# A change to a kernel

A Trainium2 kernel in raw Bass. Each change is traced through the code before it is run; then its result is given, and at the end why.

## The inputs

From the reference program:

~~~python
kernel_name = 'mk_macaron_d2_jaxref_r8_6c8524'
~~~

The reference program's inputs, by name, type and shape:

~~~text
L0_attn_x: float32 [2, 512, 512]
L0_attn_w_attn: float32 [1536, 512]
L0_attn_w_proj: float32 [512, 512]
L0_attn_adapter_wte: float32 [10, 512]
L0_attn_gating: float32 [1]
L0_ffn_W: float32 [512, 512]
L0_ffn_b: float32 [512]
L0_ffn_A: float32 [512, 32]
L0_ffn_Bmat: float32 [32, 512]
L0_ffn_LiMEs: float32 [8, 32]
L1_attn_wq: float32 [4096, 512]
L1_attn_wk: float32 [1024, 512]
L1_attn_wv: float32 [1024, 512]
L1_attn_wo: float32 [512, 4096]
L1_ffn_gate_w: float32 [16, 512]
L1_ffn_w_gate_up: float32 [16, 256, 512]
L1_ffn_w_down: float32 [16, 512, 128]
L1_ffn_shared_w_gate_up: float32 [1024, 512]
L1_ffn_shared_w_down: float32 [512, 512]
~~~

## The kernel

This version passes the check below. Parts that the changes do not touch are left out, as marked.

~~~python
from contextlib import ExitStack
import numpy as np
import concourse.bass as bass
from concourse import mybir
F32 = mybir.dt.float32
F32R = mybir.dt.float32r
BF16 = mybir.dt.bfloat16
U32 = mybir.dt.uint32
ALU = mybir.AluOpType
ACT = mybir.ActivationFunctionType
AX = mybir.AxisListType.X
RMAX = bass.bass_isa.ReduceOp.max
P = 128
B, T, C = 2, 512, 512
NT = B * T // P
TB = T // P
KC = C // P
H0, HD0, AK = 32, 16, 10
GH = P // HD0
NG0 = H0 // GH
PAIRS = GH // 2
# ... lines 22 to 38 left out
    def sb(self, name, shape, dt=F32):
        return self.ctx.enter_context(self.nc.sbuf_tensor(f"{self.name}_{name}", shape, dt))
    def ps(self, name, shape, dt=F32):
        return self.ctx.enter_context(self.nc.psum_tensor(f"{self.name}_{name}", shape, dt))
    def sem(self, name):
        Stage.used.append(self.nc.alloc_semaphore(f"{self.name}_{name}"))
        return Stage.used[-1]
def wait(eng, sem, count):
    if not (isinstance(count, int) and count <= 0):
        eng.wait_ge(sem, count)
# ... lines 49 to 57 left out
def spread(ap, shape):
    return ap.unsqueeze(len(shape) - 1).broadcast_to(shape)
# ... lines 60 to 125 left out
def lime_ffn_stage(nc, env, dram, name):
    x, xhi, xlo, ident = env["x"], env["xhi"], env["xlo"], env["ident"]
    with ExitStack() as ctx:
# ... lines 129 to 134 left out
        peak, peaks, scale = s.sb("peak", [P, 4]), s.sb("peaks", [P, 4]), s.sb("scale", [P, 2])
# ... lines 136 to 142 left out
        bank = [s.ps(f"bank{n}", [P, 512]) for n in range(8)]
# ... lines 144 to 289 left out
def moe_stage(nc, env, dram, name):
    x, xhi, xlo, ident = env["x"], env["xhi"], env["xlo"], env["ident"]
    NC = KC * 2 * MI + C
    with ExitStack() as ctx:
# ... lines 294 to 319 left out
        with nc.Block() as block:
            @block.sync
            def _(sp):
# ... lines 323 to 326 left out
                with sp.Fori(0, last_pair) as i:
                    for slot in range(2):
                        wait(sp, wlo_ready[slot], i + 1)
                        sp.dma_start(raw[slot][:, :], dram["moe_w"][bass.ds(2 * i + 2 + slot, 1), :, :].rearrange("a p n -> p (a n)")).then_inc(loaded[slot], 16)
# ... lines 331 to 361 left out
            def _(act):
                def split_hi(slot, n, downs):
                    wait(act, loaded[slot], 16 * n + 16)
                    wait(act, down_ready, downs)
                    act.activation(whi[slot][:, :], raw[slot][:, :], ACT.Copy).then_inc(whi_ready[slot], 1)
                def body(i):
                    last = isinstance(i, int) and i == last_pair
                    for j, (slot, half) in enumerate(STEPS):
# ... lines 370 to 374 left out
                        act.activation(ahi[half][:, :], prod[half][:, :], ACT.Copy).then_inc(ahi_ready, 1)
# ... lines 376 to 382 left out
            def _(pool):
                def split_lo(slot, n):
                    wait(pool, whi_ready[slot], n + 1)
                    pool.tensor_tensor(wlo[slot][:, :], raw[slot][:, :], whi[slot][:, :], ALU.subtract).then_inc(wlo_ready[slot], 1)
# ... lines 387 to 390 left out
            def _(dve):
                def body(i):
                    def add(j):
                        slot, half = STEPS[j]
                        for t in range(TB):
# ... lines 396 to 398 left out
                            dve.scalar_tensor_tensor(out=x[:, tile, :], in0=down[t][:, :],
                                                     scalar=comb[:, tile, bass.ds(2 * i + slot, 1)], in1=x[:, tile, :],
                                                     op0=ALU.mult, op1=ALU.add).then_inc(added[t], 1)
                    for j, (slot, half) in enumerate(STEPS):
# ... lines 403 to 405 left out
                        dve.tensor_tensor(prod[half][:, :], sil[half][:, :], up[half][:, :], ALU.mult).then_inc(prod_ready[half], 1)
                        wait(dve, ahi_ready, 4 * i + j + 1)
                        dve.tensor_tensor(alo[half][:, :], prod[half][:, :], ahi[half][:, :], ALU.subtract).then_inc(alo_ready, 1)
# ... lines 409 to 412 left out
def router_stage(nc, env, dram, name, comb):
    xhi, xlo, ident = env["xhi"], env["xlo"], env["ident"]
    with ExitStack() as ctx:
# ... lines 416 to 421 left out
        one, two = s.sb("one", [P, NT, E1]), s.sb("two", [P, NT, E1])
        mx, sm, rs = s.sb("mx", [P, NT]), s.sb("sm", [P, NT]), s.sb("rs", [P, NT])
        top, at, atf = s.sb("top", [P, NT, 8]), s.sb("at", [P, NT, 8], U32), s.sb("atf", [P, NT, 8])
# ... lines 425 to 430 left out
        with nc.Block() as block:
# ... lines 432 to 451 left out
            def _(act):
                act.wait_ge(loaded, 32)
                act.activation(ghi[:, :, :], gw[:, :, :], ACT.Copy).then_inc(ghi_ready, 1)
                act.wait_ge(logit_ready, 1)
                act.activation(ex[:, :, :], lg[:, :, :], ACT.Exp).then_inc(exp_ready, 1)
            @block.vector
            def _(dve):
# ... lines 459 to 466 left out
                dve.tensor_tensor(glo[:, :, :], gw[:, :, :], ghi[:, :, :], ALU.subtract).then_inc(glo_ready, 1)
# ... lines 468 to 472 left out
                dve.tensor_tensor(lg[:, :, :], lp[:, :, :], spread(mx[:, :], [P, NT, E1]), ALU.subtract).then_inc(logit_ready, 1)
# ... lines 474 to 481 left out
                for t in range(NT):
                    dve.max_index(at[:, t, :], top[:, t, :], pr[:, t, :]).then_inc(route, 1)
# ... lines 484 to 495 left out
def gqa_stage(nc, env, dram, name):
    x, xhi, xlo, ident = env["x"], env["xhi"], env["xlo"], env["ident"]
    SCALE = float(D1) ** -0.5
    NU = B * G1
    with ExitStack() as ctx:
# ... lines 501 to 528 left out
        pthi_ready, ptlo_ready, out_ready = s.sem("pthi_ready"), s.sem("ptlo_ready"), s.sem("out_ready")
        ohi_ready, olo_ready = s.sem("ohi_ready"), s.sem("olo_ready")
# ... lines 531 to 535 left out
        def final(g):
            return isinstance(g, int) and g == LAST
# ... lines 538 to 543 left out
        def out_tile(u):
            at = (u - 5) % NU
            return at // TB, at % TB
        with nc.Block() as block:
            @block.sync
            def _(sp):
                for k in ("kv", "q", "o"):
                    sp.dma_start(raw[k][:, :], dram["gqa_" + k][0]).then_inc(loaded[k], 16)
                with sp.Fori(0, LAST) as g:
                    for k in ("kv", "q", "o"):
                        wait(sp, wlo_ready[k], pieces[k] * (g + 1))
                        sp.dma_start(raw[k][:, :], dram["gqa_" + k][bass.ds(g + 1, 1), :, :].rearrange("a p n -> p (a n)")).then_inc(loaded[k], 16)
            @block.tensor
            def _(pe):
# ... lines 558 to 576 left out
                def q_part(g, u, k):
                    b, head = divmod(u, G1)
                    if k == 0:
                        wait(pe, qlo_ready, NU * g + u)
# ... lines 581 to 586 left out
                def scores(g, u, t):
                    b, n = u // G1, 4 * u + t
                    if t == 0:
                        wait(pe, qlo_ready, NU * g + u + 1)
# ... lines 591 to 602 left out
                def values(g, u):
                    b = u // G1
                    wait(pe, ptlo_ready, QT * g + 4 * u + 4)
                    wait(pe, olo_ready, NU * g + u - 1)
                    if u % G1 == 0:
                        wait(pe, vlo_ready, 2 * g + b + 1)
                    for k in range(TB):
                        last = three_passes(pe, outp[u % 2][:, :], col(vhi, b * TB + k), col(vlo, b * TB + k),
                                            pthi[:, k, :], ptlo[:, k, :], k == 0, k == TB - 1)
                    last.then_inc(out_ready, 1)
                def out_projection(g, u):
                    b, t = out_tile(u)
                    of = g if u >= 5 else g - 1
                    wait(pe, olo_ready, NU * of + G1 * (b + 1))
# ... lines 617 to 686 left out
            def _(act):
                def split_hi(k, n, piece=0):
                    wait(act, loaded[k], 16 * n + 16)
                    w = parts[k] // pieces[k]
                    act.activation(col(whi[k], piece, w), col(raw[k], piece, w), ACT.Copy).then_inc(whi_ready[k], 1)
                def q_hi(g, u):
                    wait(act, q_ready, NU * g + u + 1)
                    act.activation(qhi[u % 2][:, :], qbank[:, :], ACT.Copy, scale=SCALE).then_inc(qhi_ready, 1)
                def k_hi(n, half):
                    wait(act, k_ready, n)
                    act.activation(col(khi, half, T), sbank[:, :], ACT.Copy).then_inc(khi_ready, 1)
                def v_copy(n):
                    wait(act, v_ready, n)
                    act.activation(vt[:, :], sbank[:, :], ACT.Copy).then_inc(v_copied, 1)
                def v_hi(n, half):
                    wait(act, vt_ready, n)
                    act.activation(col(vhi, half, T), sbank[:, :], ACT.Copy).then_inc(vhi_ready, 1)
                def turned_hi(g, u, t):
                    wait(act, turned_ready, QT * g + 4 * u + t + 1)
                    act.activation(pthi[:, :, t * P:(t + 1) * P], turned[t % 2][:, :].rearrange("p (k q) -> p k q", k=TB),
                                   ACT.Copy).then_inc(pthi_ready, 1)
                def out_hi(g, u):
                    wait(act, out_ready, NU * g + u + 1)
                    act.activation(ohi[:, u, :], outp[u % 2][:, :], ACT.Copy).then_inc(ohi_ready, 1)
# ... lines 711 to 761 left out
            def _(pool):
                def split_lo(k, n, piece=0):
                    wait(pool, whi_ready[k], pieces[k] * n + piece + 1)
                    w = parts[k] // pieces[k]
                    pool.tensor_tensor(col(wlo[k], piece, w), col(raw[k], piece, w), col(whi[k], piece, w),
                                       ALU.subtract).then_inc(wlo_ready[k], 1)
                def body(g):
                    for u in range(NU):
                        for t in range(TB):
                            slot = u % 2 * TB + t
                            wait(pool, rinv_ready, QT * g + 4 * u + t + 1)
                            pool.tensor_tensor(prob[u % 2][:, t, :], prob[u % 2][:, t, :],
                                               rinv[:, slot:slot + 1].broadcast_to([P, T]), ALU.mult).then_inc(norm_ready, 1)
# ... lines 775 to 786 left out
            def _(dve):
                def q_lo(g, u):
                    wait(dve, qhi_ready, NU * g + u + 1)
                    dve.scalar_tensor_tensor(out=qlo[u % 2][:, :], in0=qbank[:, :], scalar=SCALE, in1=qhi[u % 2][:, :],
                                             op0=ALU.mult, op1=ALU.subtract).then_inc(qlo_ready, 1)
                def k_lo(n, half):
                    wait(dve, khi_ready, n)
                    dve.tensor_tensor(col(klo, half, T), sbank[:, :], col(khi, half, T), ALU.subtract).then_inc(klo_ready, 1)
                def v_lo(n, half):
                    wait(dve, vhi_ready, n)
                    dve.tensor_tensor(col(vlo, half, T), sbank[:, :], col(vhi, half, T), ALU.subtract).then_inc(vlo_ready, 1)
                def turned_lo(g, u, t):
                    wait(dve, pthi_ready, QT * g + 4 * u + t + 1)
                    dve.tensor_tensor(ptlo[:, :, t * P:(t + 1) * P], turned[t % 2][:, :].rearrange("p (k q) -> p k q", k=TB),
                                      pthi[:, :, t * P:(t + 1) * P], ALU.subtract).then_inc(ptlo_ready, 1)
                def out_lo(g, u):
                    wait(dve, ohi_ready, NU * g + u + 1)
                    dve.tensor_tensor(olo[:, u, :], outp[u % 2][:, :], ohi[:, u, :], ALU.subtract).then_inc(olo_ready, 1)
# ... lines 805 to 808 left out
                def inverse(g, u, t):
                    slot = u % 2 * TB + t
                    wait(dve, exp_ready, QT * g + 4 * u + t + 1)
                    dve.reciprocal(rinv[:, slot:slot + 1], rsum[:, slot:slot + 1]).then_inc(rinv_ready, 1)
# ... lines 813 to 853 left out
def adapter_attention_stage(nc, env, dram, name):
    with ExitStack() as ctx:
        s = Stage(nc, ctx, name)
        q, k, v = (s.sb(n, [P, NG0 * B, TB, P]) for n in "qkv")
        ak, av = s.sb("ak", [GH * AK, NG0, P]), s.sb("av", [GH * AK, NG0, P])
# ... lines 859 to 861 left out
def qkv_block(nc, env, dram, name, q, k, v, ak, av):
    xhi, xlo = env["xhi"], env["xlo"]
    with ExitStack() as ctx:
# ... lines 865 to 878 left out
        half = HD0 // 2
# ... lines 880 to 882 left out
        with nc.Block() as block:
            @block.sync
            def _(sp):
                for c in range(2):
                    sp.dma_start(raw[c][:, :, :], dram["w_attn"][:, :, c * C:(c + 1) * C]).then_inc(loaded[c], 16)
# ... lines 888 to 890 left out
                sp.dma_start(raw[0][:, :, :], dram["w_attn"][:, :, 2 * C:3 * C]).then_inc(loaded[2], 16)
            @block.tensor
            def _(pe):
                rots = plains = 0
                for c in range(3):
# ... lines 896 to 899 left out
                    for t in range(NT + (c > 0)):
# ... lines 901 to 910 left out
                        else:
                            out, ready = plain[plains % 2], plain_ready
                            out = out[0:GH * AK, :] if adapter else out[:, :]
# ... lines 914 to 921 left out
            def _(act):
                def split(c, wait):
                    act.wait_ge(loaded[c], 16)
                    wait()
                    act.activation(whi[c % 2][:, :, :], raw[c % 2][:, :, :], ACT.Copy).then_inc(whi_ready, 1)
# ... lines 927 to 929 left out
                act.activation(pre_hi[:, :, :], pre[:, :, :], ACT.Copy).then_inc(pre_hi_ready, 1)
                split(2, lambda: act.wait_ge(rot_ready, NT))
                act.wait_ge(plain_ready, 1)
                act.activation(ak[:, :, :], plain[0][0:GH * AK, :].rearrange("p (g f) -> p g f", f=P), ACT.Copy).then_inc(plain_taken, 1)
                for t in range(NT):
                    act.wait_ge(plain_ready, t + 2)
                    act.activation(place(v, t), plain[(t + 1) % 2][:, :].rearrange("p (g f) -> p g f", f=P), ACT.Copy).then_inc(plain_taken, 1)
                act.wait_ge(plain_ready, NT + 2)
                act.activation(av[:, :, :], plain[(NT + 1) % 2][0:GH * AK, :].rearrange("p (g f) -> p g f", f=P), ACT.Copy)
            @block.gpsimd
            def _(pool):
                for n in range(2 * NT):
                    dst, t = (q, k)[n // NT], n % NT
                    pool.wait_ge(turned, 3 * (n + 1))
                    pool.tensor_tensor(place(dst, t), tc[n % 2][:, :, :].rearrange("p (g h) d -> p g (h d)", g=NG0),
                                       ts[n % 2][:, :, :].rearrange("p (g h) d -> p g (h d)", g=NG0), ALU.add).then_inc(summed, 1)
            @block.vector
            def _(dve):
                def split(c):
                    dve.wait_ge(whi_ready, c + 1)
                    dve.tensor_tensor(wlo[c % 2][:, :, :], raw[c % 2][:, :, :], whi[c % 2][:, :, :], ALU.subtract).then_inc(wlo_ready, 1)
# ... lines 951 to 953 left out
                dve.tensor_tensor(pre_lo[:, :, :], pre[:, :, :], pre_hi[:, :, :], ALU.subtract).then_inc(pre_lo_ready, 1)
                for n in range(2 * NT):
                    c, t = divmod(n, NT)
                    tt, bank = t % TB, rot[n % 4][:, :].rearrange("p (h d) -> p h d", d=HD0)
                    if n == NT:
                        split(2)
                    cos = rope[:, 2 * c, tt, :].unsqueeze(1).broadcast_to([P, H0, HD0])
                    sin = rope[:, 2 * c + 1, tt, :].unsqueeze(1).broadcast_to([P, H0, HD0])
# ... lines 962 to 964 left out
                    dve.tensor_tensor(tc[n % 2][:, :, :], bank, cos, ALU.mult).then_inc(turned, 1)
                    dve.tensor_tensor(ts[n % 2][:, :, 0:half], bank[:, :, half:HD0], sin[:, :, 0:half], ALU.mult).then_inc(turned, 1)
                    dve.tensor_tensor(ts[n % 2][:, :, half:HD0], bank[:, :, 0:half], sin[:, :, half:HD0], ALU.mult).then_inc(turned, 1)
def heads_block(nc, env, dram, name, q, k, v, ak, av):
    xhi, xlo, ident = env["xhi"], env["xlo"], env["ident"]
    NU = 2 * NG0 * B
    HU = GH // 2
    SL = 4
    XROW = 3 * HD0
# ... lines 974 to 976 left out
    NAG = TB * GH
    PLACE = [0, 2, 1, 3]
    with ExitStack() as ctx:
        s = Stage(nc, ctx, name)
        qe = [s.sb(f"qe{n}", [P, TB, 2, SL, HD0], F32R) for n in range(2)]
        ke = [s.sb(f"ke{n}", [P, TB, 2, SL, HD0], F32R) for n in range(2)]
        qt, kt = (s.sb(n, [P, 8, T], F32R) for n in ("qt", "kt"))
        slab_at = [4 * sum(WIDE[:kn]) for kn in range(TB)]
        slabs = s.sb("slabs", [P, 4 * sum(WIDE)])
        vz = [s.sb(f"vz{n}", [P, TB, GH, 32]) for n in range(2)]
        akt, akt_all = s.sb("akt", [P, PAIRS, 2 * AK], F32R), s.sb("akt_all", [P, NG0, PAIRS * 2 * AK], F32R)
        avb = s.sb("avb", [GH * AK, P])
        nmx = [s.sb(f"nmx{n}", [P, 2, TB]) for n in range(2)]
        nsp = [s.sb(f"nsp{n}", [P, 2, 2, TB], F32R) for n in range(2)]
# ... lines 991 to 997 stand in the diff
        dump = [s.sb(f"dump{n}", [P, T]) for n in range(2)]
        pairmask, headmask, gating = s.sb("pairmask", [P, 2 * AK]), s.sb("headmask", [GH * AK, P]), s.sb("gating", [P, 1])
        score = [s.ps(f"score{n}", [P, 512]) for n in range(2)]
        across = [s.ps(f"across{n}", [P, 512]) for n in range(3)]
        outp, prep, misc = s.ps("outp", [P, 512]), s.ps("prep", [P, 512]), s.ps("misc", [P, 512])
        c_loaded, cleared = s.sem("c_loaded"), s.sem("cleared")
        built, turned, copied = s.sem("built"), s.sem("turned"), s.sem("copied")
        score_ready, maxed, split_ready = s.sem("score_ready"), s.sem("maxed"), s.sem("split_ready")
        shift_ready, shift_copied = s.sem("shift_ready"), s.sem("shift_copied")
        shift_loaded = [s.sem(f"shift_loaded{n}") for n in range(2)]
# ... lines 1008 to 1014 stand in the diff
        NCONST = 4
        NCLEAR = 8
        ake = slabs[0:2 * AK, 0:NG0 * GH * SL * HD0].rearrange("p (n s d) -> p n s d", s=SL, d=HD0)
        def slab(kn):
            return slabs[:, slab_at[kn]:slab_at[kn] + 4 * WIDE[kn]].rearrange("p (h w) -> p h w", h=4)
        def rows(i):
            return slice(64 * i, 64 * i + 64)
        class Turn:
            def __init__(self, n):
                self.n = n
            def unit(self, d=0):
                return self.n + d
            def pair(self, d, ab):
                return 2 * (self.n + d) + ab
            def has(self, d=0):
                return 0 <= self.n + d < NU
            def slot(self, d, ab):
                return (self.n + d) % 4 * 2 + ab
            def half(self, d=0):
                return (self.n + d) % 2
            def group(self, d=0):
                return (self.n + d) // 2
            def buf(self, d=0):
                return (self.n + d) // 2 % 2
        def pipeline(turn):
            for n in range(-3, NU + 2):
                turn(Turn(n))
        with nc.Block() as block:
            @block.sync
            def _(sp):
                for tile, src in ((maskrow[:, T - P:T], "causal"), (pairmask[:, :], "pairmask"), (headmask[:, :], "headmask"), (gating[:, :], "gating")):
                    sp.dma_start(tile, dram[src]).then_inc(c_loaded, 16)
                def shift(u, d, ab):
                    m = u.pair(d, ab)
                    wait(sp, shift_copied, m + 1)
                    wait(sp, copied, 2 * m + 2)
                    for n in range(4):
                        at = 64 * (n // 2) + XROW + n % 2
                        sp.dma_start(qt[at:at + 1, u.slot(d, ab), :].bitcast(F32),
# ... lines 1054 to 1058 left out
                pipeline(turn)
            @block.tensor
            def _(pe):
                def turn_pair(u, d, ab, which):
                    m = u.pair(d, ab)
# ... lines 1064 to 1071 stand in the diff
                def scores(u, d, ab, use):
                    m, slot = u.pair(d, ab), u.slot(d, ab)
                    r, bank = rows(use % 2), score[use % 2]
                    if use == 0:
                        wait(pe, copied, 2 * m + 2)
                    wait(pe, maxed, 8 * m + MAXED[use - 2] if use >= 2 else 8 * m - 8 + MAXED[use + 4])
                    for t in ((0, 2), (3,), (1,))[use // 2]:
                        at = P if t == 2 else 0
                        last = pe.matmul(bank[:, at:at + (t + 1) * P], qt[r, slot, t * P:(t + 1) * P], kt[r, slot, 0:(t + 1) * P], start=True, stop=True)
                    last.then_inc(score_ready, 1)
# ... lines 1082 to 1088 stand in the diff
                    if two < 2:
                        wait(pe, shift_loaded[two], 64 * (u.unit() + 1))
                    w = WIDE[kn]
                    for n in range(2):
                        wait(pe, exp_ready, 12 * u.unit() + 2 * two + n - 2)
                        if kn < 2:
                            ab = two % 2
                            pe.matmul(across[(2 * two + n) % 3][:, 0:w], kt[rows(n), u.slot(0, ab), kn * P:(kn + 1) * P],
                                      qt[rows(n), u.slot(0, ab), kn * P:T], start=True, stop=True).then_inc(across_ready, 1)
                    if kn >= 2:
                        for ab in range(2):
                            for n in range(2):
                                last = pe.matmul(across[(2 * two + n) % 3][:, ab * w:ab * w + w], kt[rows(n), u.slot(0, ab), kn * P:(kn + 1) * P],
                                                 qt[rows(n), u.slot(0, ab), kn * P:T], start=True, stop=True)
                                if ab == 1:
                                    last.then_inc(across_ready, 1)
                def values(u, d, kn):
                    wait(pe, kept, 4 * u.unit(d) + kn + 1)
                    if kn == 0:
                        wait(pe, vz_ones, 2)
                        wait(pe, vz_built, u.group(d) + 1)
                        wait(pe, ot_copied, u.unit(d))
                    for h in range(HU):
                        last = pe.matmul(outp[32 * h:32 * h + 32, kn * P:T], vz[u.buf(d)][:, kn, u.half(d) * HU + h, :], slab(kn)[:, PLACE[h], :],
# ... lines 1113 to 1140 stand in the diff
                    last.then_inc(apt_ready, 1)
                def final(u):
                    n = u.group(-3)
                    wait(pe, normed, 2 * n + 2)
                    wait(pe, apt_copied, n + 1)
                    wait(pe, avb_built, n + 1)
                    pe.matmul(misc[:, :], avb[:, :], apt[:, :], start=True, stop=False)
                    for t in range(TB):
                        last = pe.matmul(misc[:, t * P:(t + 1) * P], ytok[:, t, :], ident[:, :], start=False, stop=t == TB - 1)
                    last.then_inc(out_ready, 1)
                def turn(u):
                    for two in range(6):
                        ab, use = ((1, 2 * two) if two < 3 else (0, 2 * two - 6))
                        d = 1 if two < 3 else 2
                        if u.has(d):
                            scores(u, d, ab, use)
                        if u.has():
                            crossed(u, two)
                        if u.has(d):
                            scores(u, d, ab, use + 1)
                        if two == 0:
                            if u.has(2):
# ... lines 1163 to 1195 stand in the diff
                                        ident[0:2 * AK, 0:2 * AK])
                last.then_inc(aket_ready, 1)
                wait(pe, akt_ready, 1)
                wait(pe, cleared, NCLEAR)
                pipeline(turn)
            @block.scalar
            def _(act):
                def turned_copy(u, d, ab, which):
                    m = u.pair(d, ab)
                    wait(act, turned, 2 * m + which + 1)
                    act.activation((qt, kt)[which][:, u.slot(d, ab), :], prep[:, :], ACT.Copy).then_inc(copied, 1)
                def shift_copy(u, ab):
                    m = u.pair(1, ab)
                    wait(act, shift_ready, m + 1)
                    wait(act, shift_loaded[ab], 64 * u.unit(1))
                    act.activation(xrow[ab][:, :], prep[0:16, 0:P], ACT.Copy, scale=-1.0).then_inc(shift_copied, 1)
                def exps(u, two):
                    kn = 0 if two < 2 else 1 if two < 4 else two - 2
                    wait(act, pv_done, 4 * u.unit(-1) + kn + 1)
                    w = WIDE[kn]
                    for n in range(2):
                        use = 2 * two + n
                        wait(act, across_ready, 12 * u.unit() + use + 1)
                        if kn < 2:
                            dst, src = slab(kn)[:, 2 * n + two % 2, :], across[use % 3][:, 0:w]
                        else:
                            dst, src = slab(kn)[:, 2 * n:2 * n + 2, :], across[use % 3][:, 0:2 * w].rearrange("p (h w) -> p h w", h=2)
                        act.activation(dst, src, ACT.Exp).then_inc(exp_ready, 1)
                def out_copy(u):
                    wait(act, pv_done, 4 * u.unit(-1) + 4)
                    wait(act, token_ready, u.unit(-1))
                    act.activation(ot[:, :], outp[:, :], ACT.Copy).then_inc(ot_copied, 1)
                def turn(u):
# ... lines 1229 to 1264 stand in the diff
                    act.activation(ake[:, :, slot, :].bitcast(F32R), src, ACT.Copy).then_inc(ake_step, 1)
                wait(act, akt_ready, 1)
                pipeline(turn)
            @block.gpsimd
            def _(pool):
                def expand(u, d, ab, which):
                    m, n = u.pair(d, ab), u.group(d)
                    h = (u.half(d) * HU + 2 * ab) * HD0
                    src = (q, k)[which][:, bass.ds(n, 1), :, h:h + 2 * HD0].rearrange("p a t (h d) -> p (a t) h d", d=HD0)
                    dst = (qe, ke)[which][ab]
                    wait(pool, turned, 2 * m - 3 + which)
                    for slot in ((0, 2), (0, 1))[which]:
                        pool.tensor_copy(dst[:, :, :, slot, :], src).then_inc(built, 1)
                    wait(pool, built, 6 * m + 3 * which + 1)
                    pool.tensor_tensor(dst[:, :, :, 1 + which, :], src, dst[:, :, :, 0, :].bitcast(F32), ALU.subtract).then_inc(built, 1)
                def split(u, ab):
# ... lines 1281 to 1285 left out
                    pool.tensor_tensor(nsp[ab][:, :, 1, :], nmx[ab][:, :, :], nsp[ab][:, :, 0, :].bitcast(F32), ALU.subtract).then_inc(split_ready, 1)
                def keep(u, d, kn):
                    wait(pool, exp_ready, 12 * u.unit(d) + ENDS[kn])
                    at = slab(kn)[:, :, 0:P]
                    pool.affine_select(at, at, [[0, 4], [1, P]], ALU.is_ge, 0.0, base=0, channel_multiplier=-1).then_inc(kept, 1)
                def value_tiles(u):
                    n = u.group(1)
                    wait(pool, pv_done, 8 * n - 8)
                    wait(pool, vz_ones, 2)
                    pool.tensor_copy(vz[u.buf(1)][:, :, :, 0:HD0], v[:, bass.ds(n, 1), :, :].rearrange("p a t (h d) -> p (a t) h d", d=HD0)).then_inc(vz_built, 1)
                def turn(u):
                    if u.has(-1):
                        keep(u, -1, 3)
                    if u.has(1):
                        split(u, 0)
                    if u.has(2):
                        expand(u, 2, 1, 0)
# ... lines 1303 to 1311 stand in the diff
                        split(u, 1)
                    if u.has(3):
                        expand(u, 3, 0, 0)
                    if u.has():
                        keep(u, 0, 1)
                    if u.has(3):
                        expand(u, 3, 0, 1)
                    if u.has():
                        keep(u, 0, 2)
                    if u.half() and u.has(1):
                        value_tiles(u)
# ... lines 1323 to 1332 stand in the diff
                for a in ke:
                    pool.memset(a[:, :, :, 3, 0:2].bitcast(F32), 1.0).then_inc(cleared, 1)
                for a in ke:
                    pool.memset(a[:, :, :, 3, 2:HD0].bitcast(F32), 0.0).then_inc(cleared, 1)
                pool.memset(ake[:, :, 3, :], 0.0).then_inc(cleared, 1)
                pool.memset(maskrow[:, 0:T - P], 0.0).then_inc(cleared, 1)
                for a in vz:
# ... lines 1340 to 1345 stand in the diff
                def maxes(u, d, ab, use):
                    m = u.pair(d, ab)
                    if use == 0:
                        wait(dve, split_ready, 2 * m - 2)
                    wait(dve, score_ready, 6 * m + use + 1)
                    for n, t in enumerate(((0, 2), (3,), (1,))[use // 2]):
                        at, w = P if t == 2 else 0, (t + 1) * P
                        done = 8 * m + (MAXED[use - 1] if use else 0) + n
                        wait(dve, maxed, done - 1)
# ... lines 1355 to 1387 stand in the diff
                        d = 1 if two < 3 else 2
# ... lines 1389 to 1408 stand in the diff
                dve.tensor_tensor(akt_all[:, :, :].rearrange("p g (a n) -> p (g a) n", n=2 * AK),
                                  misc[:, 0:NG0 * PAIRS * 2 * AK].rearrange("p (a n) -> p a n", n=2 * AK),
                                  pairmask[:, :].unsqueeze(1).broadcast_to([P, NG0 * PAIRS, 2 * AK]), ALU.mult).then_inc(akt_ready, 1)
                pipeline(turn)
def projection_block(nc, env, dram, name):
    x, xhi, xlo = env["x"], env["xhi"], env["xlo"]
    with ExitStack() as ctx:
        s = Stage(nc, ctx, name)
        raw, whi, wlo = s.sb("raw", [P, KC, C]), s.sb("whi", [P, KC, C], F32R), s.sb("wlo", [P, KC, C], F32R)
        bank = [s.ps(f"bank{n}", [P, C]) for n in range(4)]
        loaded, whi_ready, wlo_ready, out_ready, added = (s.sem(n) for n in ("loaded", "whi_ready", "wlo_ready", "out_ready", "added"))
        with nc.Block() as block:
# ... lines 1421 to 1424 left out
            def _(act):
                act.wait_ge(loaded, 16)
                act.activation(whi[:, :, :], raw[:, :, :], ACT.Copy).then_inc(whi_ready, 1)
            @block.tensor
            def _(pe):
                pe.wait_ge(wlo_ready, 1)
                for t in range(NT):
                    if t >= 4:
                        pe.wait_ge(added, t - 3)
                    tok = slice(t * P, (t + 1) * P)
# ... lines 1435 to 1437 left out
                    last.then_inc(out_ready, 1)
            @block.vector
            def _(dve):
                dve.wait_ge(whi_ready, 1)
                dve.tensor_tensor(wlo[:, :, :], raw[:, :, :], whi[:, :, :], ALU.subtract).then_inc(wlo_ready, 1)
                for t in range(NT):
                    dve.wait_ge(out_ready, t + 1)
# ... lines 1445 to 1454 left out
def macaron_kernel(nc, dram, out, stages=None):
    with ExitStack() as ctx:
        s = Stage(nc, ctx, "all")
        env = {"x": s.sb("x", [P, NT, C]), "ident": s.sb("ident", [P, P]),
# ... lines 1459 to 1468 left out
def constants():
    f = np.float32
    causal = np.where(np.arange(P)[None, :] <= np.arange(P)[:, None], f(0), f(-3e38)).astype(f)
    theta = (f(1) / f(10000.0) ** (np.arange(0, HD0, 2, dtype=f) / f(HD0))).astype(f)
    angle = np.outer(np.arange(T, dtype=f), theta).astype(f)
    angle = np.concatenate([angle, angle], 1).astype(np.float64)
    sign = np.where(np.arange(HD0) < HD0 // 2, -1.0, 1.0)
    cos, sin = np.cos(angle), np.sin(angle) * sign
    rope = np.stack([cos * 0.25, sin * 0.25, cos, sin]).astype(f).reshape(4, TB, P, HD0).transpose(2, 0, 1, 3)
    rows = np.arange(P)[:, None]
    return {
# ... lines 1480 to 1485 left out
        "pairmask": (rows // 64 == np.arange(2 * AK)[None, :] // AK).astype(f),
        "headmask": (np.arange(GH * AK)[:, None] // AK == np.arange(P)[None, :] // HD0).astype(f),
# ... lines 1488 to 1523 left out
~~~

## The check

Each version is built for the chip and then run in the instruction-level simulator with its race detector on. The run must end, and the outputs must be finite and agree with the reference within bounds. A version can fail by a data race, a semaphore race, a deadlock, NaN or inf, wrong values, a read of memory that it has not written, or a refusal by the build. The simulator fills memory that was never written with NaN and refuses most reads of bytes that still belong to an earlier tile.

## Change 1, to the kernel above

~~~diff
--- before.py
+++ after.py
@@ -991,7 +991,8 @@
         xrow = [s.sb(f"xrow{n}", [16, P], F32R) for n in range(2)]
         ot, ytok = s.sb("ot", [P, T]), s.sb("ytok", [P, TB, P])
         rinv = s.sb("rinv", [P, TB * HU])
-        amax, asum, ainv, ginv = (s.sb(n, [P, NAG]) for n in ("amax", "asum", "ainv", "ginv"))
+        amax, asum, ainv = (s.sb(n, [P, NAG]) for n in ("amax", "asum", "ainv"))
+        gatemask = s.sb("gatemask", [GH * AK, P])
         asub, aprob = (s.sb(n, [P, NAG, AK]) for n in ("asub", "aprob"))
         apt = s.sb("apt", [GH * AK, T])
         maskrow = s.sb("maskrow", [P, T])
@@ -1008,7 +1009,8 @@
         across_ready, exp_ready, kept, pv_done = s.sem("across_ready"), s.sem("exp_ready"), s.sem("kept"), s.sem("pv_done")
         vz_ones, vz_built, ot_copied, token_ready, inverted, normed = (s.sem(n) for n in ("vz_ones", "vz_built", "ot_copied", "token_ready", "inverted", "normed"))
         ake_step, aket_ready, akt_ready, akt_built, avb_built = (s.sem(n) for n in ("ake_step", "aket_ready", "akt_ready", "akt_built", "avb_built"))
-        ascore_ready, astep, asub_ready, aexp_ready, ginv_ready = (s.sem(n) for n in ("ascore_ready", "astep", "asub_ready", "aexp_ready", "ginv_ready"))
+        ascore_ready, astep, asub_ready, aexp_ready, inverse_ready = (s.sem(n) for n in ("ascore_ready", "astep", "asub_ready", "aexp_ready", "inverse_ready"))
+        gated = s.sem("gated")
         aprob_ready, apt_ready, apt_copied = s.sem("aprob_ready"), s.sem("apt_ready"), s.sem("apt_copied")
         out_ready, ohi_ready, olo_ready = s.sem("out_ready"), s.sem("ohi_ready"), s.sem("olo_ready")
         xh, xl = (a[:, :, :].rearrange("p k n -> p (k n)") for a in (xhi, xlo))
@@ -1064,8 +1066,8 @@
                     src = (qe, ke)[which][ab]
                     wait(pe, built, 6 * m + 3 + 3 * which)
                     wait(pe, copied, 2 * m + which)
-                    if which == 1:
-                        wait(pe, shift_copied, m - 1)
+                    if which == 0:
+                        wait(pe, shift_copied, m - 2)
                     for t in range(TB):
                         last = pe.transpose(prep[:, t * P:(t + 1) * P], src[:, t, :, :, :].rearrange("p h s d -> p (h s d)").bitcast(F32), ident[:, :])
                     last.then_inc(turned, 1)
@@ -1082,7 +1084,7 @@
                 def shift_turn(u, ab):
                     m = u.pair(1, ab)
                     wait(pe, split_ready, 2 * m + 2)
-                    wait(pe, copied, 2 * m + 5 if u.has(2) else 4 * NU)
+                    wait(pe, copied, 2 * m + 6 if u.has(2) else 4 * NU)
                     pe.transpose(prep[0:16, 0:P], nsp[ab][:, :, :, :].rearrange("p i s t -> p (i s t)").bitcast(F32), ident[:, :]).then_inc(shift_ready, 1)
                 def crossed(u, two):
                     kn = 0 if two < 2 else 1 if two < 4 else two - 2
@@ -1113,28 +1115,36 @@
                                          start=kn == 0, stop=kn == TB - 1)
                     last.then_inc(pv_done, 1)
                 def tokens(u):
-                    wait(pe, ot_copied, u.unit(-1) + 1)
-                    if u.half(-1):
-                        wait(pe, apt_copied, u.group(-1) + 1)
+                    n = u.unit(-2)
+                    wait(pe, ot_copied, n + 1)
+                    if u.half():
+                        wait(pe, asub_ready, (n + 3) // 2)
                     else:
-                        wait(pe, asub_ready, u.group(-1) + 1)
+                        wait(pe, ohi_ready, (n - 1) // 2)
+                        wait(pe, olo_ready, (n - 1) // 2)
+                    wait(pe, normed, n)
                     for t in range(TB):
                         last = pe.transpose(misc[:, t * P:(t + 1) * P], ot[:, t * P:(t + 1) * P], ident[:, :])
                     last.then_inc(token_ready, 1)
                 def adapter_scores(u):
                     n = u.group()
                     wait(pe, akt_built, n + 1)
-                    wait(pe, ohi_ready, n)
-                    wait(pe, olo_ready, n)
-                    for t in range(TB):
-                        for p in range(PAIRS):
-                            at = t * GH * AK + p * 2 * AK
-                            last = pe.matmul(misc[:, at:at + 2 * AK], qt[:, u.slot(p // 2 - 1, p % 2), t * P:(t + 1) * P], akt[:, p, :], start=True, stop=True)
-                    last.then_inc(ascore_ready, 1)
+                    wait(pe, apt_copied, n)
+                    wait(pe, normed, 2 * n - 1)
+                    for i in range(2):
+                        r = slice(64 * i, 64 * i + XROW)
+                        wait(pe, ascore_ready, 2 * n + i)
+                        for t in range(TB):
+                            for p in range(PAIRS):
+                                at = (t * GH + 2 * p + i) * AK
+                                last = pe.matmul(misc[:, at:at + AK], qt[r, u.slot(p // 2, p % 2), t * P:(t + 1) * P], akt[r, p, i * AK:(i + 1) * AK],
+                                                 start=True, stop=True)
+                        last.then_inc(ascore_ready, 1)
                 def adapter_turn(u):
                     n = u.group(-2)
                     wait(pe, aprob_ready, n + 1)
                     wait(pe, normed, 2 * n + 1)
+                    wait(pe, asub_ready, n + 1)
                     for t in range(TB):
                         last = pe.transpose(misc[0:GH * AK, t * P:(t + 1) * P],
                                             aprob[:, t * GH:(t + 1) * GH, :].rearrange("p h k -> p (h k)"), ident[:, :])
@@ -1163,33 +1173,34 @@
                                 turn_pair(u, 2, 0, 0)
                             if u.has(-1):
                                 values(u, -1, 2)
-                            if u.half() and u.has(-3):
-                                final(u)
+                            if u.has(-2):
+                                tokens(u)
                         if two == 1:
-                            if u.has(1):
-                                shift_turn(u, 0)
+                            if u.has(2):
+                                turn_pair(u, 2, 0, 1)
                             if u.has(-1):
                                 values(u, -1, 3)
-                            if u.has(2):
-                                turn_pair(u, 2, 0, 1)
-                            if not u.half() and u.has(-2):
-                                adapter_turn(u)
-                        if two == 2 and u.half() and u.has():
-                            adapter_scores(u)
+                        if two == 2 and u.has(1):
+                            shift_turn(u, 0)
                         if two == 3:
                             if u.has(2):
                                 turn_pair(u, 2, 1, 0)
                             if u.has():
                                 values(u, 0, 0)
+                            if not u.half() and u.has(-2):
+                                adapter_turn(u)
+                            if u.half() and u.has(-3):
+                                final(u)
                         if two == 4:
+                            if u.has(2):
+                                turn_pair(u, 2, 1, 1)
+                            if not u.half() and u.has():
+                                adapter_scores(u)
+                        if two == 5:
                             if u.has(1):
                                 shift_turn(u, 1)
-                            if u.has(-1):
-                                tokens(u)
-                            if u.has(2):
-                                turn_pair(u, 2, 1, 1)
-                        if two == 5 and u.has():
-                            values(u, 0, 1)
+                            if u.has():
+                                values(u, 0, 1)
                 wait(pe, ake_step, 4)
                 for n in range(NG0 * PAIRS):
                     last = pe.transpose(misc[:, n * 2 * AK:(n + 1) * 2 * AK], ake[:, 2 * n:2 * n + 2, :, :].rearrange("p n s d -> p (n s d)"),
@@ -1229,36 +1240,36 @@
                     for two in range(6):
                         if u.has():
                             exps(u, two)
-                        if two == 0 and u.has(2):
-                            turned_copy(u, 2, 0, 0)
-                        if two == 1:
-                            if u.half() and u.has(-3):
-                                n = u.group(-3)
-                                wait(act, out_ready, n + 1)
-                                act.activation(xh[:, bass.ds(n * T, T)], misc[:, :], ACT.Copy).then_inc(ohi_ready, 1)
-                            if u.has(1):
-                                shift_copy(u, 0)
+                        if two == 0:
                             if u.has(2):
-                                turned_copy(u, 2, 0, 1)
+                                turned_copy(u, 2, 0, 0)
+                            if u.half() and u.has():
+                                n = u.group()
+                                wait(act, asub_ready, n + 1)
+                                act.activation(asub[:, :, :], asub[:, :, :], ACT.Exp, scale=float(HD0 ** 0.5 / C ** 0.5)).then_inc(aexp_ready, 1)
+                        if two == 1 and u.has(2):
+                            turned_copy(u, 2, 0, 1)
                         if two == 2:
                             if u.has(-1):
                                 out_copy(u)
+                            if u.has(1):
+                                shift_copy(u, 0)
+                        if two == 3:
+                            if u.has(2):
+                                turned_copy(u, 2, 1, 0)
                             if not u.half() and u.has(-2):
                                 n = u.group(-2)
                                 wait(act, apt_ready, n + 1)
                                 wait(act, out_ready, n)
                                 act.activation(apt[:, :], misc[0:GH * AK, :], ACT.Copy).then_inc(apt_copied, 1)
-                        if two == 3 and u.has(2):
-                            turned_copy(u, 2, 1, 0)
-                        if two == 4:
-                            if u.has(1):
-                                shift_copy(u, 1)
-                            if u.has(2):
-                                turned_copy(u, 2, 1, 1)
-                            if u.half() and u.has():
-                                n = u.group()
-                                wait(act, asub_ready, n + 1)
-                                act.activation(asub[:, :, :], asub[:, :, :], ACT.Exp, scale=float(HD0 ** 0.5 / C ** 0.5)).then_inc(aexp_ready, 1)
+                            if u.half() and u.has(-3):
+                                n = u.group(-3)
+                                wait(act, out_ready, n + 1)
+                                act.activation(xh[:, bass.ds(n * T, T)], misc[:, :], ACT.Copy).then_inc(ohi_ready, 1)
+                        if two == 4 and u.has(2):
+                            turned_copy(u, 2, 1, 1)
+                        if two == 5 and u.has(1):
+                            shift_copy(u, 1)
                 src = ak[0:2 * AK, :, :].rearrange("p g (h d) -> p (g h) d", d=HD0)
                 wait(act, cleared, NCLEAR)
                 for slot in (0, 1):
@@ -1303,9 +1314,9 @@
                         expand(u, 2, 1, 1)
                     if not u.half() and u.has(-2):
                         n = u.group(-2)
-                        wait(pool, ginv_ready, n + 1)
+                        wait(pool, inverse_ready, n + 1)
                         wait(pool, apt_ready, n)
-                        pool.tensor_tensor(aprob[:, :, :], asub[:, :, :], spread(ginv[:, :], [P, NAG, AK]), ALU.mult).then_inc(aprob_ready, 1)
+                        pool.tensor_tensor(aprob[:, :, :], asub[:, :, :], spread(ainv[:, :], [P, NAG, AK]), ALU.mult).then_inc(aprob_ready, 1)
                     if u.has():
                         keep(u, 0, 0)
                     if u.has(1):
@@ -1323,10 +1334,10 @@
                     if u.half() and u.has():
                         n = u.group()
                         wait(pool, out_ready, n)
-                        pool.tensor_tensor(avb[:, :], av[:, bass.ds(n // B, 1), :].rearrange("p a f -> p (a f)"), headmask[:, :], ALU.mult).then_inc(avb_built, 1)
+                        pool.tensor_tensor(avb[:, :], av[:, bass.ds(n // B, 1), :].rearrange("p a f -> p (a f)"), gatemask[:, :], ALU.mult).then_inc(avb_built, 1)
                     if not u.half() and u.has():
                         n = u.group()
-                        wait(pool, ascore_ready, n)
+                        wait(pool, ascore_ready, 2 * n)
                         pool.tensor_copy(akt[:, :, :].rearrange("p a n -> p (a n)"), akt_all[:, bass.ds(n // B, 1), :].rearrange("p a n -> p (a n)")).then_inc(akt_built, 1)
                 for a in qe:
                     pool.memset(a[:, :, :, 3, :].bitcast(F32), 0.0).then_inc(cleared, 1)
@@ -1340,6 +1351,7 @@
                     pool.memset(a[:, :, :, HD0:32], 1.0).then_inc(vz_ones, 1)
                 wait(pool, c_loaded, 16 * NCONST)
                 wait(pool, akt_ready, 1)
+                wait(pool, gated, 1)
                 pipeline(turn)
             @block.vector
             def _(dve):
@@ -1355,33 +1367,31 @@
                         dve.tensor_tensor_reduce(dump[done % 2][:, 0:w], score[use % 2][:, at:at + w], maskrow[:, T - w:T], 1.0, -3e38, ALU.add, ALU.max,
                                                  nmx[ab][:, use % 2, t:t + 1]).then_inc(maxed, 1)
                 def norm(u):
-                    U = u.unit(-1)
+                    n, half = u.unit(-2), u.half()
                     grp = misc[:, :].rearrange("p (n c) -> p n c", c=32)
-                    wait(dve, token_ready, U + 1)
+                    wait(dve, token_ready, n + 1)
                     dve.reciprocal(rinv[:, :], grp[:, :, HD0]).then_inc(inverted, 1)
-                    wait(dve, inverted, U + 1)
-                    if not u.half(-1):
-                        wait(dve, out_ready, u.group(-1))
-                    dst = ytok[:, :, u.half(-1) * 64:u.half(-1) * 64 + 64].rearrange("p t (h d) -> p t h d", d=HD0)
+                    wait(dve, inverted, n + 1)
+                    if not half:
+                        wait(dve, out_ready, n // 2)
+                    dst = ytok[:, :, half * 64:half * 64 + 64].rearrange("p t (h d) -> p t h d", d=HD0)
                     dve.tensor_tensor(dst, grp[:, :, 0:HD0].rearrange("p (t h) d -> p t h d", h=HU),
                                       rinv[:, :].rearrange("p (t h) -> p t h", h=HU).unsqueeze(3).broadcast_to([P, TB, HU, HD0]), ALU.mult).then_inc(normed, 1)
                 def adapter_softmax(u):
                     n = u.group()
                     grp = misc[:, 0:NAG * AK].rearrange("p (n k) -> p n k", k=AK)
-                    wait(dve, ascore_ready, n + 1)
+                    wait(dve, ascore_ready, 2 * n + 2)
                     dve.tensor_reduce(amax[:, :], grp, AX, ALU.max).then_inc(astep, 1)
-                    wait(dve, astep, 3 * n + 1)
+                    wait(dve, astep, 2 * n + 1)
                     wait(dve, aprob_ready, n)
                     dve.tensor_tensor(asub[:, :, :], grp, spread(amax[:, :], [P, NAG, AK]), ALU.subtract).then_inc(asub_ready, 1)
                 def adapter_inverse(u):
                     n = u.group()
                     wait(dve, aexp_ready, n + 1)
                     dve.tensor_reduce(asum[:, :], asub[:, :, :], AX, ALU.add).then_inc(astep, 1)
-                    wait(dve, astep, 3 * n + 2)
-                    dve.reciprocal(ainv[:, :], asum[:, :]).then_inc(astep, 1)
-                    wait(dve, astep, 3 * n + 3)
+                    wait(dve, astep, 2 * n + 2)
                     wait(dve, aprob_ready, n)
-                    dve.tensor_scalar(ginv[:, :], ainv[:, :], gating[:, 0:1], None, ALU.mult).then_inc(ginv_ready, 1)
+                    dve.reciprocal(ainv[:, :], asum[:, :]).then_inc(inverse_ready, 1)
                 def turn(u):
                     for two in range(6):
                         ab, use = ((1, 2 * two) if two < 3 else (0, 2 * two - 6))
@@ -1389,20 +1399,21 @@
                         if u.has(d):
                             maxes(u, d, ab, use)
                             maxes(u, d, ab, use + 1)
-                        if two == 1 and u.half() and u.has(-3):
-                            n = u.group(-3)
-                            wait(dve, out_ready, n + 1)
-                            wait(dve, ohi_ready, n + 1)
-                            dve.tensor_tensor(xl[:, bass.ds(n * T, T)], misc[:, :], xh[:, bass.ds(n * T, T)], ALU.subtract).then_inc(olo_ready, 1)
-                        if two == 3 and u.half() and u.has():
-                            adapter_softmax(u)
+                        if two == 2 and u.has(-2):
+                            norm(u)
+                        if two == 4 and u.half() and u.has():
+                            adapter_inverse(u)
                         if two == 5:
-                            if u.has(-1):
-                                norm(u)
-                            if u.half() and u.has():
-                                adapter_inverse(u)
+                            if not u.half() and u.has():
+                                adapter_softmax(u)
+                            if u.half() and u.has(-3):
+                                n = u.group(-3)
+                                wait(dve, out_ready, n + 1)
+                                wait(dve, ohi_ready, n + 1)
+                                dve.tensor_tensor(xl[:, bass.ds(n * T, T)], misc[:, :], xh[:, bass.ds(n * T, T)], ALU.subtract).then_inc(olo_ready, 1)
                 src = ak[0:2 * AK, :, :].rearrange("p g (h d) -> p (g h) d", d=HD0)
                 wait(dve, c_loaded, 16 * NCONST)
+                dve.tensor_scalar(gatemask[:, :], headmask[:, :], gating[0:GH * AK, 0:1], None, ALU.mult).then_inc(gated, 1)
                 wait(dve, ake_step, 2)
                 dve.tensor_tensor(ake[:, :, 2, :].bitcast(F32R), src, ake[:, :, 0, :], ALU.subtract).then_inc(ake_step, 2)
                 wait(dve, aket_ready, 1)
~~~

### Trace

1. The diff in order.
 - `ginv` goes, `gatemask` [80,128] comes.
 - Semaphore `ginv_ready` becomes `inverse_ready`; `gated` is new.
 - `turn_pair` waits `shift_copied` at `which == 0`, count m - 2.
 - `shift_turn` waits `copied` 2m + 6.
 - `tokens` moves to unit(-2), with new counts guarding bank `misc`.
 - `adapter_scores` becomes two passes over 48 rows and moves to even turns.
 - `adapter_turn` gains an `asub_ready` wait.
 - PE `turn` is reordered, and ACT `turn` likewise.
 - Pool reads `ainv` and `gatemask`, and waits `ascore_ready` 2n.
 - DVE `norm` uses unit(-2), `astep` counts fall to two per group, and its `turn` is reordered.
 - DVE writes `gatemask` before the pipeline.

2. Constants: GH = 8, NG0 = 4, PAIRS = 4, NU = 16, HU = 4, NAG = 32. Turns N run from -3 to 17. Unit 15 gets tokens at N = 17, and group 7 gets its final at N = 17 ((17 - 3)//2 = 7), so no stage is cut off.

3. `gatemask`: DVE waits `c_loaded`, multiplies `headmask` by `gating[0:80]`, then increments `gated`. Pool waits `gated` 1 before `pipeline`. SBUF operands with equal start partitions are legal. Net SBUF growth is about 0.4 KiB per partition. This closes.

4. `adapter_scores` operands. For i = 0 the rows are 0:48, for i = 1 they are 64:112. Columns are `(t*8 + 2p + i)*10`, at most 310 to 320, inside 512. Rows 48, 49, 112 and 113, where the shift DMA writes, stay out. The Trainium skill's PSUM page says writes from different row tiles into one bank must not overlap. The wait `ascore_ready, 2 * n + i` with i = 1 holds pass two until pass one's last matmul has completed; consumers use 2n + 2 and 2n. This closes too.

5. Does `prep` hang or race? At turn N, pair (2,0) has m = 2N + 4, so it waits `shift_copied` 2N + 2; the copies of turn N - 1 reach exactly that. Pair (2,1) waits 2N + 3, met by ACT's two == 2. `shift_turn` ab = 0 waits `copied` 4N + 10, which is the second copy of pair 2N + 4, at two == 1. For ab = 1 it is 4N + 12, at two == 4. Past `has(2)` it is 64, the total. No cycle is visible.

6. Does the adapter chain hang? At N = 4, n = 2: `apt_copied` 2 comes from `adapter_turn` of group 1 at two == 3. `normed` 3 comes from units 0 to 2. `akt_built` 3 comes at the end of Pool's turn 4, after `keep(0, 2)`. That needs exps through two == 4, whose crossed matmuls PE issues before `adapter_scores`. `asub_ready` 3 follows in DVE's two == 5, Exp in turn 5, inverse in turn 5 at two == 4, aprob in Pool turn 6, transpose in turn 6. `astep` runs 2n + 1, 2n + 2. Each increment precedes its waiter.

7. Who holds `misc`, turn by turn? Odd turn: tokens (two 0), norm (two 2), final (two 3), read by ACT into `xh` and by DVE into `xl` (two 5). Even turn: tokens (two 0), norm, `adapter_turn`, apt copy, `adapter_scores`, softmax. Each handover needs its own count.
 - Odd N, n = N - 2: scores of group (n + 1)/2 give `asub_ready` (n + 3)/2, and the wait is `(n + 3) // 2`. At N = 3, n = 1: 2, covering groups 0 and 1. Exact.
 - `adapter_turn` and final wait `normed` 2n + 1 and 2n + 2, i.e. the norm of the same turn. Exact.
 - `adapter_scores` waits `apt_copied` n. Exact.

8. Even N: is the preceding final's result read before tokens overwrites it? The lines are `wait(pe, ohi_ready, (n - 1) // 2)` and `wait(pe, olo_ready, (n - 1) // 2)`. At N = 4, n = 2, so both counts are 0. Turn 3 ran final for group (3 - 3)//2 = 0, whose readers raise the semaphores to 1. At N = 6, n = 4: count 1, while final of group 1 in turn 5 needs 2. At N = 16, n = 14: count 6, needed 7. Every even trip from N = 4 is one short.

9. Does another wait close it? For ACT's `xh` read at turn 3 two == 3: `turned_copy` (2,1,1) follows it on ACT at two == 4. `turn_pair(u, 2, 0, 0)` at N = 4 waits `copied` 2m = 24, which includes that copy, so this reader is ordered.

10. For DVE's `xl` read in turn 3, two == 5, placed after both `maxes` calls:
 - PE's waits before tokens in turn 4 start with scores use 0 and use 1 of pair (1,1). Eight maxes per pair are counted; `MAXED` itself is left out. They wait at most 8m, the maxes of the previous pair's use 5, and these come before `xl` on DVE.
 - `normed` 2 is the norm of unit 1 at turn 3, two == 2, also earlier.
 - `ot_copied` 3 is an ACT copy at turn 3, two == 2.
 - `values(-1, 2)` waits `kept`, from Pool, which rests on `exp_ready`. Pool's turn 3 splits rest on earlier maxes.
 - `built` and `copied` lead to Pool and ACT. `crossed` rests on `exp_ready` and on `shift_loaded`, whose chain goes back to ACT's two == 2 shift copy.
 None lies after `xl` on DVE. The next maxes on DVE after it answer turn 4's scores, but PE waits on those only from two == 1, after tokens is issued.

11. So four transposes into `misc[:, 0:512]` are unordered against a DVE `tensor_tensor` reading all of `misc`. The old code had `adapter_scores` waiting `ohi_ready` and `olo_ready` n before reusing the bank; that pair went with the move. The skill's PSUM page also makes TensorE write with VectorE read on one bank and quadrant a collision.

12. Weighing: operands, counts of the adapter chain, `prep` and `gatemask` hold. The one fault is the count `(n - 1) // 2` for `olo_ready`, first reached at turn 4 and repeated on each later even turn. A missing order is present whatever the timing, so the race detector is expected to report it before any value check. The forecast is a data race on `misc`.

Verdict before the run: it fails with a data race (chance of passing: 6 in 100).

### Result

The version failed with a data race.

~~~text
PsumBankConflict: PSUM bank conflict (core 0): PE WRITE(st1b_misc) and the earlier DVE READ(st1b_misc) both use PSUM bank 7, partitions 0-31, and nothing orders them: the earlier instruction is DVE instruction #415 and engine PE is only synchronized with DVE instructions through #414.
Prior Instruction I-5659 : DVE TensorTensor wait:S[st1b_ohi_ready]>=1 out=[dt.float32r@all_xlo_set:[[4096, 128], [1, 512]]] in=[dt.float32@st1b_misc_set:[[512, 128], [1, 512]], dt.float32r@all_xhi_set:[[4096, 128], [1, 512]]] op=AluOpType.subtract  update:S[st1b_olo_ready]++1
Current Instruction I-2187 :  PE Matmult wait:S[st1b_normed]>=2 out=[dt.float32@st1b_misc_set:[[512, 128], [1, 128]]] in=[dt.float32@all_ident_set:[[128, 128], [1, 128]], dt.float32@st1b_ot_set:[[512, 128], [1, 128]]] start_tensor_calc=True stop_tensor_calc=True is_transpose=True tile_size=(128, 128) tile_position=(0, 0) 
~~~

## Trying a fix

Steps 8 to 10 found it: DVE #415, raising `olo_ready` to 1, against PE's `normed>=2` transpose, n = 2. Even turns need n // 2. The odd branch slips too: step 7's count reaches 9 of 8 at turn 17, where only `apt_copied` 8 guards `misc`.

~~~diff
--- before.py
+++ after.py
@@ -1119,8 +1119,9 @@
                     wait(pe, ot_copied, n + 1)
                     if u.half():
-                        wait(pe, asub_ready, (n + 3) // 2)
+                        wait(pe, asub_ready, min((n + 3) // 2, NU // 2))
+                        wait(pe, apt_copied, (n + 1) // 2)
                     else:
-                        wait(pe, ohi_ready, (n - 1) // 2)
-                        wait(pe, olo_ready, (n - 1) // 2)
+                        wait(pe, ohi_ready, n // 2)
+                        wait(pe, olo_ready, n // 2)
                     wait(pe, normed, n)
                     for t in range(TB):
~~~

At even turn N the previous turn's final raises both counts to n // 2, so DVE's read precedes the transposes; nothing in that read needs turn N of PE, so no cycle appears. At turn 17 the counts become 8 and 8, both reached, and ACT's last copy out of `misc` is ordered. The remaining risk is another fault after turn 4 that the first stop hid; the steady-state counts recounted from the printed lines hold. Chance of passing: 88 in 100.

The patched version passed the check.

The pass confirms the count `n // 2`; the patched version was not run on a chip. The odd-branch lines passed only together with it, and no run showed the hang at turn 17, so their need rests on recounting. What the try calls ACT's last copy out of `misc` is its last copy into `apt`, at turn 16; ACT reads `misc` once more at turn 17, into `xh`, after that turn's final. The patch cures the race and keeps the reordering. It gives up PE's early start on a bank still being read. The `apt_copied` wait adds order at turn 17 alone, since elsewhere `adapter_scores` already waits for that copy.

## Why change 1 failed

Two engines on one PSUM bank and quadrant must be ordered: the message applies this rule. Before the change `adapter_scores` waited both semaphores for n, its own group's index.

The odd branch breaks a second rule, which no run reported: a wait may not ask for more increments than the program makes. `adapter_softmax` raises `asub_ready` once per group, and no group starts at turn 16. The earlier `tokens` asked `asub_ready` for its own group's index plus one on even units, and on odd units waited for `apt_copied` instead.

A chip would be harmed if the accesses overlap: the Trainium skill's PSUM page gives status 1004 with wrong reads, and an earlier overwrite also spoils `xl`. The wait beyond the total would hang it.

The trace in hindsight. The forecast was right. Step 8 decided it, with step 10 excluding other orders; the message's agreement through #414 settles the doubt over the left-out `MAXED`. Step 7 is false where it calls the odd count "Exact": it tested n = 1 only, and at n = 15 the wait is 9 against 8 increments of `asub_ready`. Step 12 is false in "The one fault is the count": by recount the hang at N = 17 is a second fault, which the first stop hid and the patched version does not have. The recounts of steps 8 and 9 hold.

To carry over. When a change shifts a pipeline stage to another turn and rewrites its bank handover waits, recompute each count against the last reader's increment on both parities, and on the final turn compare it with the total increments that exist.
